# A change to a kernel

A Trainium2 kernel in raw Bass. Each change is traced through the code before it is run; then its result is given, and at the end why.

## The inputs

The reference program's inputs, by name, type and shape:

~~~text
x: float32 [8, 128, 128]
ctx_768: float32 [8, 77, 96]
L0_xattn_q_w: float32 [128, 128]
L0_xattn_q_b: float32 [128]
L0_xattn_kv_w: float32 [96, 256]
L0_xattn_kv_b: float32 [256]
L0_xattn_proj_w: float32 [128, 128]
L0_xattn_proj_b: float32 [128]
L0_ffn_norm_scale: float32 [128]
L0_ffn_wg: float32 [128, 16]
L0_ffn_bg: float32 [16]
L0_ffn_w1: float32 [16, 128, 256]
L0_ffn_b1: float32 [16, 256]
L0_ffn_w2: float32 [16, 128, 128]
L0_ffn_b2: float32 [16, 128]
L1_xattn_Wq: float32 [128, 1024]
L1_xattn_Wk: float32 [96, 1024]
L1_xattn_Wv: float32 [96, 1024]
L1_xattn_Wo: float32 [1024, 128]
L1_xattn_bo: float32 [128]
L1_ffn_Wr: float32 [128, 8]
L1_ffn_br: float32 [8]
L1_ffn_W1: float32 [8, 128, 512]
L1_ffn_b1: float32 [8, 512]
L1_ffn_W2: float32 [8, 512, 128]
L1_ffn_b2: float32 [8, 128]
~~~

## The kernel

This version passes the check below. Parts that the changes do not touch are left out, as marked.

~~~python
from contextlib import ExitStack
import numpy as np
import concourse.bass as bass
from concourse import mybir
ALU = mybir.AluOpType
ACT = mybir.ActivationFunctionType
F32 = mybir.dt.float32
I32 = mybir.dt.int32
U32 = mybir.dt.uint32
AX_X = mybir.AxisListType.X
B = 8
T = 128
D = 128
M = 77
DC = 96
NH = 16
HD = (8, 64)
NG = 4
GH = NH // NG
GM = GH * M
E = (16, 8)
TOPK = (4, 1)
REGION = 8
UNIT = (2, 1)
CAND = tuple(REGION // u for u in UNIT)
UNITS = tuple(B * TOPK[n] // UNIT[n] + E[n] for n in range(2))
# ... lines 27 to 33 stand in the diff
RING = 4
TURNS = tuple(UNITS[n] // DEPTH[n] for n in range(2))
STORES = tuple(DEPTH[n] * TURNS[n] // RING for n in range(2))
LAG_H, LAG_HS, LAG_Y = (2, 1), 3, (4, 2)
C_ID = 0
C_LT = C_ID + 128
C_ONE = C_LT + 128
C_IOTA = C_ONE + 128
C_HEAD = C_IOTA + 48
C_RB = C_HEAD + 4
C_PL = C_RB + 16
C_PL_W = 3 + 16
C_NH = C_PL + 2 * C_PL_W
C_ALL = C_NH + 1
def shape_constants():
    c = np.zeros((128, C_ALL), np.float32)
    p = np.arange(128)
    c[:, C_ID:C_ID + 128] = np.eye(128)
    c[:, C_LT:C_LT + 128] = p[:, None] < p[None, :]
    c[:, C_ONE:C_ONE + 128] = 1
    c[:, C_IOTA:C_IOTA + 48] = np.arange(48)
    c[:, C_HEAD:C_HEAD + 4] = (p[:, None] % 32) // 8 == np.arange(4)[None, :]
    c[:, C_RB:C_RB + 16] = np.arange(16) * REGION * 128
    for layer in range(2):
        o = C_PL + layer * C_PL_W
        e, t = p // CAND[layer], p % CAND[layer]
        c[:, o] = 128 * UNIT[layer] * t
        c[:, o + 1] = REGION * e + UNIT[layer] * t - REGION * E[layer]
        c[:, o + 2] = e
        c[:, o + 3:o + 3 + E[layer]] = 128 * UNIT[layer] * (e[:, None] < np.arange(E[layer])[None, :])
    c[:, C_NH] = -0.5
    return c
BANK = ({"xnT": "M", "pv": "OOOO", "oT": "M", "logits": "M", "proj": "M", "rank": "M"},
        {"xT": "M", "q": "M", "xnT": "O", "pv": "OMMO", "oT": "O", "logits": "O", "proj": "M", "rank": "O"})
def plan_banks():
# ... lines 69 to 72 left out
    for n in range(2):
        use(f"T{n}", "k0", n)
# ... lines 75 to 78 left out
    for n in range(2):
        use(f"T{n}", "q0", n)
# ... lines 81 to 133 left out
    def base(layer):
        for n in range(2):
            use(f"T{n}", "gT", layer, n)
        for n in range(2):
            use(f"T{n}", "b2", layer, n)
    def loop(layer):
        for bank, share in LOOP_SHARE.items():
# ... lines 141 to 144 left out
    for n in range(16):
        use(f"S{n % 4}", "k1", n)
# ... lines 147 to 161 left out
def build(nc, x, ctxT, cst, q_w, q_b, kv_w, kv_b, proj_w, proj_b, norm_s, wg, bg, wp0, b2_0,
# ... lines 163 to 167 left out
    with ExitStack() as ctx:
        def sb(name, shape, dt=F32):
            return ctx.enter_context(nc.sbuf_tensor(name, shape, dt))
        def sem(name):
            return ctx.enter_context(nc.semaphore(name))
        bank = {n: ctx.enter_context(nc.psum_tensor(f"bank_{n}", [128, 512], F32))
                for n in ("S0", "S1", "S2", "S3", "T0", "T1", "O", "M")}
        filled = {n: sem(f"filled_{n}") for n in bank}
        freed = {n: sem(f"freed_{n}") for n in bank}
        C = sb("C", [128, C_ALL])
        ident = C[:, C_ID:C_ID + 128]
        before = C[:, C_LT:C_LT + 128]
        ones = C[:, C_ONE:C_ONE + 128]
        X = sb("X", [128, B, D])
        XB = sb("XB", [128, B, D])
        XR = sb("XR", [128, B, D])
        XF = sb("XF", [128, B, D])
        XN = sb("XN", [128, B, D])
        X2 = sb("X2", [128, B, D])
        XA = sb("XA", [128, B, D])
        ctx_sb = sb("ctx_sb", [DC, B * M])
        qw_sb = sb("qw_sb", [128, 128])
        qb_sb = sb("qb_sb", [128, 1])
        kvw_sb = sb("kvw_sb", [DC, 256])
        kvb_sb = sb("kvb_sb", [128, 2])
        pw_sb = sb("pw_sb", [128, 128])
        pb_sb = sb("pb_sb", [128, 128])
        ns_sb = sb("ns_sb", [128, 128])
        wg_sb = sb("wg_sb", [128, 16])
        bg_sb = sb("bg_sb", [128, 16])
        b20_sb = sb("b20_sb", [16, 128])
        Wq_sb = sb("Wq_sb", [128, 1024])
        Wk_sb = sb("Wk_sb", [DC, 1024])
        Wv_sb = sb("Wv_sb", [DC, 1024])
        Wo_sb = sb("Wo_sb", [128, 8, 128])
        bo_sb = sb("bo_sb", [128, 128])
        Wr_sb = sb("Wr_sb", [128, 8])
# ... lines 205 to 214 stand in the diff
        w0 = shared[:, 0:DEPTH[0] * WCOL[0]].rearrange("p (u c) -> p u c", c=WCOL[0])
        w1 = shared[:, 0:DEPTH[1] * WCOL[1]].rearrange("p (u c) -> p u c", c=WCOL[1])
        XT1 = sb("XT1", [128, 128])
        QT1 = sb("QT1", [128, 2, 8, 128])
        XT0 = QT1[:, 0, :, :].rearrange("p c t -> p (c t)")
        scratch = sb("scratch", [128, 2 * NG * GM])
        P = scratch[:].rearrange("p (s g c) -> p s g c", s=2, g=NG)
        PT = sb("PT", [M, NG, GH * 128])
        negmax = sb("negmax", [128, NG, GH])
        recip = sb("recip", [128, NG, NH])
        OS = sb("OS", [128, 2, NH * 64])
        OT = sb("OT", [128, 8, 128])
        XNT = sb("XNT", [128, 128])
        zeros = sb("zeros", [128, 128])
        warm = sb("warm", [128, 512], mybir.dt.bfloat16)
        st6 = sb("st6", [128, B, 6])
        mv = sb("mv", [128, B, 2])
        var_eps = sb("var_eps", [128, B])
        rstd = sb("rstd", [128, B])
        rms = sb("rms", [128, B])
        rrms = sb("rrms", [128, B])
        lg = sb("lg", [128, 16])
        top8 = sb("top8", [128, 8])
        idx8 = sb("idx8", [128, 8], U32)
        vdif = sb("vdif", [128, B, 8])
        vexp = sb("vexp", [128, B, 8])
        vsum = sb("vsum", [128, B])
        vrec = sb("vrec", [128, B])
        gates = sb("gates", [128, B, 4])
        hot = sb("hot", [128, B, 4, 16])
        mask = sb("mask", [128, B, 16])
        mcum = sb("mcum", [128, B, 16])
        posm = sb("posm", [128, 16])
        prod = sb("prod", [128, 4, 16])
        slot_f = sb("slot_f", [128, B, 4])
        slot_u = sb("slot_u", [128, B, 4], U32)
        gfp = sb("gfp", [128, B, 4, 16])
        gf = sb("gf", [128, B, 16])
        mexp = sb("mexp", [128, 64])
        act_c = sb("act_c", [128, 1])
        act_bc = sb("act_bc", [128, 128])
        pos_c = sb("pos_c", [128, 1])
        ohj = sb("ohj", [128, 48])
        table = sb("table", [1, 96], I32)
        region_shift = sb("region_shift", [128, 16])
        red = sb("red", [128, B, 4])
        yslot = sb("yslot", [128, B, 4], U32)
        gfT = sb("gfT", [16, B * 128])
        G = sb("G", [128, 2, 4, 128])
        xin = sb("xin", [128, 8, 128])
        xeT = sb("xeT", [128, 8, 128])
        ha, hb, th, hu = (scratch[:, 512 * n:512 * n + 512].rearrange("p (u t) -> p u t", u=4) for n in range(4))
        hs = sb("hs", [128, 8, 128])
        h1 = (ha, hb)
        yo = sb("yo", [128, 8, 128])
        ld_x = [sem(f"ld_x{n}") for n in range(2)]
        ld_a = sem("ld_a")
        ld_b = sem("ld_b")
        ld_c = sem("ld_c")
        dve_step = sem("dve_step")
        pool_step = sem("pool_step")
        ones_v = sem("ones_v")
# ... lines 277 to 282 stand in the diff
        ln_stats = sem("ln_stats")
        ln_rstd = sem("ln_rstd")
        xa_ready = [sem(f"xa_ready_{n}") for n in ("dve", "pool")]
        exp_done = sem("exp_done")
        rt_stats = sem("rt_stats")
        rt_rstd = sem("rt_rstd")
        xn_ready = sem("xn_ready")
        vdif_ready = sem("vdif_ready")
        vexp_ready = sem("vexp_ready")
        mask_ready = sem("mask_ready")
        slot_ready = sem("slot_ready")
        scattered = [sem(f"scattered{n}") for n in range(2)]
        gf_ready = sem("gf_ready")
        mexp_ready = sem("mexp_ready")
        act_ready = sem("act_ready")
        ohj_ready = sem("ohj_ready")
        yslot_ready = sem("yslot_ready")
        base_ready = sem("base_ready")
        gathered = [sem(f"gathered{n}") for n in range(2)]
        combined = sem("combined")
        x_in = [[sem(f"x_in{n}_{q}") for q in range(RING)] for n in range(2)]
        w_in = [[sem(f"w_in{n}_{q}") for q in range(DEPTH[n])] for n in range(2)]
        bias_up = sem("bias_up")
        th_ready = sem("th_ready")
        hs_ready = sem("hs_ready")
        y_out = [[sem(f"y_out{n}_{half}") for half in range(2)] for n in range(2)]
        ha_ready = sem("ha_ready")
        hu_ready = sem("hu_ready")
        out_done = sem("out_done")
        def J(b, *what):
            return job[(b, *what)]
        def pvjob(layer, b, g):
# ... lines 315 to 317 left out
        def tbank(q):
            return f"T{q % 2}"
# ... lines 320 to 326 left out
        def unit_count(layer, i, d, q, ring=1):
# ... lines 328 to 362 left out
        def _(sp):
# ... lines 364 to 375 left out
            for n in range(2):
                sp.wait_ge(freed[f"T{n}"], J(f"T{n}", "k0", n))
                cols = slice(4 * M * n, 4 * M * (n + 1))
                for g in range(NG):
                    sp.dma_start(KF0[32 * g:32 * g + 32, GH * g:GH * g + GH, cols],
                                 KX0[32 * g:32 * g + 32, :, cols]).then_inc(keys_spread[n], 16)
            sp.wait_ge(zero_set, 1)
            xz = xs_dram[0:REGION * E[0] * 128, :].rearrange("(e r p) d -> r p e d", r=REGION, p=128)
            for r in range(REGION):
                sp.dma_start(xz[r], zeros[:, None, :].to_broadcast([128, E[0], D])).then_inc(zeroed[r], 16)
            sp.dma_start(xs_dram[REGION * E[0] * 128:rows, :].rearrange("(u p) d -> p u d", p=128),
                         zeros[:, None, :].to_broadcast([128, 2, D])).then_inc(zeroed[REGION], 16)
# ... lines 388 to 399 left out
                        if first and p == 0:
                            sp.wait_ge(scattered[layer], 16 * B * TOPK[layer])
                            sp.wait_ge(zeroed[REGION], 16)
                        load_tokens(sp, layer, i, p, first)
                    where = at(layer, p, 1, first, last)
                    if where:
                        load_weights(sp, layer, i, *where, first)
                expert_loop(sp, step, layer, 1)
            for n in range(2):
                for half in range(2):
                    sp.wait_ge(y_out[n][half], 16 * STORES[n])
            sp.wait_ge(out_done, 16 * B)
        @block.gpsimd
        def _(pool):
            steps = [0]
            def link(ins):
                steps[0] += 1
                ins.then_inc(pool_step, 1)
                pool.wait_ge(pool_step, steps[0])
            nc.gpsimd.memset(zeros[:], 0.0).then_inc(zero_set, 1)
            nc.gpsimd.memset(V0[:], 1.0).then_inc(ones_v, 1)
            nc.gpsimd.memset(KF0[:, 0:8, :], 0.0).then_inc(keys_zeroed, 1)
            def rsqrt_eps(dst, tmp, src, n):
                link(nc.gpsimd.tensor_scalar(tmp, src, EPS, None, ALU.add))
                return nc.gpsimd.tensor_tensor(dst, tmp, C[:, C_NH:C_NH + 1].to_broadcast([128, n]) if n > 1 else C[:, C_NH:C_NH + 1], ALU.pow)
            pool.wait_ge(ld_a, LD_A)
            pool.wait_ge(ln_stats, 1)
            rsqrt_eps(rstd[:], var_eps[:], mv[:, :, 1], B).then_inc(ln_rstd, 1)
            pool.wait_ge(ln_rstd, 1)
            for b in range(4, B):
                nc.gpsimd.tensor_scalar(XA[:, b, :], X[:, b, :], mv[:, b, 0:1], rstd[:, b:b + 1],
                                        ALU.subtract, ALU.mult).then_inc(xa_ready[1], 1)
# ... lines 432 to 437 stand in the diff
                    link(rsqrt_eps(rstd[:, b:b + 1], var_eps[:, b:b + 1], mv[:, b, 1:2], 1))
                    link(nc.gpsimd.tensor_scalar(rms[:, b:b + 1], mv[:, b, 1:2], rstd[:, b:b + 1], rstd[:, b:b + 1],
                                                 ALU.mult, ALU.mult))
                    rsqrt_eps(rrms[:, b:b + 1], var_eps[:, b:b + 1], rms[:, b:b + 1], 1).then_inc(rt_rstd, 1)
                else:
                    rsqrt_eps(rstd[:, b:b + 1], var_eps[:, b:b + 1], mv[:, b, 1:2], 1).then_inc(rt_rstd, 1)
            def scatter(layer, b):
                pool.wait_ge(slot_ready, layer * B + b + 1)
                if layer == 0:
                    pool.wait_ge(zeroed[b], 16)
                for k in range(TOPK[layer]):
                    nc.gpsimd.indirect_dma_start(
                        out=xs_dram, out_offset=bass.IndirectOffsetOnAxis(ap=slot_u[:, b, k:k + 1], axis=0),
                        in_=XN[:, b, :], in_offset=None).then_inc(scattered[layer], 16)
            def gather(layer, b):
                if b >= 2:
                    pool.wait_ge(combined, layer * B + b - 1)
                for k in range(TOPK[layer]):
                    nc.gpsimd.indirect_dma_start(
                        out=G[:, b % 2, k, :], out_offset=None, in_=ys_dram[layer],
                        in_offset=bass.IndirectOffsetOnAxis(ap=yslot[:, b, k:k + 1], axis=0))\
                        .then_inc(gathered[b % 2], 16)
            def ln_pow(b):
                pool.wait_ge(ln_stats, b + 2)
                rsqrt_eps(rstd[:, b:b + 1], var_eps[:, b:b + 1], mv[:, b, 1:2], 1).then_inc(ln_rstd, 1)
            for b in range(B + 2):
                if 0 <= b - 1 < B:
                    route_rstd(0, b - 1)
                if 0 <= b - 2 < B:
                    scatter(0, b - 2)
            def expert_steps(layer):
                def step(i, p, first, last):
# ... lines 470 to 483 left out
            for half in range(2):
                pool.wait_ge(y_out[0][half], 16 * STORES[0])
            nc.gpsimd.memset(V1[:, :, :, HD[1]:HD[1] + 1], 1.0).then_inc(ones_v, 1)
# ... lines 487 to 504 left out
            for half in range(2):
                pool.wait_ge(y_out[1][half], 16 * STORES[1])
# ... lines 507 to 510 left out
        def _(act):
            act.dma_start(C[:], cst).then_inc(ld_a, 16)
# ... lines 513 to 515 left out
            def copy_out(bk, n, dst, src, func=ACT.Copy, **kw):
                act.wait_ge(filled[bk], n)
                nc.scalar.activation(dst, src, func, **kw).then_inc(freed[bk], 1)
            act.wait_ge(ld_a, LD_A)
            act.wait_ge(ones_v, 1)
            for n in range(2):
                bk = ("O", "M")[n]
                copy_out(bk, J(bk, "v0", n), V0[:, 4 * n:4 * n + 4, :, 0:8],
                         bank[bk][0:M, :].rearrange("p (b h d) -> p b h d", b=4, h=NH))
            copy_out("S0", J("S0", "xT0", 0), XT0[:, 0:512], bank["S0"][:])
            copy_out("T0", J("T0", "q0", 0), QT0[:, 0:512], bank["T0"][:], ACT.Identity, bias=qb_sb[:, 0:1])
            def exps(layer, b, g):
                act.wait_ge(freed[f"S{g}"], J(f"S{g}", "scores", layer, b, g))
                pg = P[:, b % 2, g, :]
                nc.scalar.activation(pg, pg, ACT.Exp, scale=float(HD[layer]) ** -0.5).then_inc(exp_done, 1)
            def pT_out(layer, b, g):
# ... lines 532 to 537 left out
                bk = f"T{g % 2}"
                copy_out(bk, J(bk, "pT", layer, b, g), PT[:, g, :], bank[bk][0:M, :])
            def xT_out(b):
                if b > 0:
                    act.wait_ge(filled["M"], J("M", "q", b - 1, 1))
                copy_out("M", J("M", "xT", b), XT1[:], bank["M"][:, 0:128])
            def q_out(b, n):
                if b >= 2:
                    act.wait_ge(filled["S3"], J("S3", "scores", 1, b - 2, 3))
                copy_out("M", J("M", "q", b, n), QT1[:, b % 2, 4 * n:4 * n + 4, :],
                         bank["M"][:, :].rearrange("p (c t) -> p c t", c=4))
            def oT_out(layer, b, n):
                bk, done = BANK[layer]["oT"], BANK[layer]["proj"]
                if b > 0:
                    act.wait_ge(filled[done], J(done, "proj", layer, b - 1))
                elif layer:
                    act.wait_ge(filled["M"], J("M", "proj", 0, B - 1))
                if layer:
                    copy_out(bk, J(bk, "oT", layer, b, n), OT[:, 4 * n:4 * n + 4, :],
                             bank[bk][:].rearrange("p (c t) -> p c t", c=4))
                else:
                    copy_out(bk, J(bk, "oT", layer, b, n), OT[:, 0, :], bank[bk][:, 0:128],
                             ACT.Identity, bias=kvb_sb[:, 1:2])
            def xnT_out(layer, b):
                bk, done = BANK[layer]["xnT"], BANK[layer]["logits"]
                if b > 0:
                    act.wait_ge(filled[done], J(done, "logits", layer, b - 1))
                elif layer:
                    act.wait_ge(filled["M"], J("M", "logits", 0, B - 1))
                copy_out(bk, J(bk, "xnT", layer, b), XNT[:], bank[bk][:, 0:128])
            def gate_exps(layer, b):
                act.wait_ge(vdif_ready, layer * B + b + 1)
                w = (4, 8)[layer]
# ... lines 571 to 580 stand in the diff
                for b in range(B + 2):
                    now, following, last, routed = b < B, b + 1 < B, 0 <= b - 1 < B, 0 <= b - 2 < B
                    if now:
                        pT_out(0, b, 0)
                    if routed:
                        xnT_out(0, b - 2)
                    if not now:
                        k1_out(8 * (b - B), 2)
                    if now:
                        pT_out(0, b, 1)
                    if following:
                        exps(0, b + 1, 0)
                    if last:
                        oT_out(0, b - 1, 0)
                    if not now:
                        k1_out(8 * (b - B) + 2, 2)
                    if now:
                        pT_out(0, b, 2)
                    if following:
                        exps(0, b + 1, 1)
                    if routed:
                        gate_exps(0, b - 2)
                    if not now:
                        k1_out(8 * (b - B) + 4, 4)
                    if now:
                        pT_out(0, b, 3)
                    if following:
                        exps(0, b + 1, 2)
                        exps(0, b + 1, 3)
            def attention_1():
                for g in range(NG):
                    exps(1, 0, g)
                for b in range(B + 2):
                    now, following, last, routed = b < B, b + 1 < B, 0 <= b - 1 < B, 0 <= b - 2 < B
                    if now:
                        pT_out(1, b, 0)
                    if following:
                        xT_out(b + 1)
                    if now:
                        pT_out(1, b, 1)
                    if last:
                        oT_out(1, b - 1, 0)
                    if following:
                        q_out(b + 1, 0)
                        q_out(b + 1, 1)
                    if now:
                        pT_out(1, b, 2)
                    if last:
                        oT_out(1, b - 1, 1)
                    if following:
                        exps(1, b + 1, 0)
                    if now:
                        pT_out(1, b, 3)
                    if following:
                        exps(1, b + 1, 1)
                    if routed:
                        xnT_out(1, b - 2)
                        gate_exps(1, b - 2)
                    if following:
                        exps(1, b + 1, 2)
                        exps(1, b + 1, 3)
            def gT_out(layer):
                for n in range(2):
                    bk = f"T{n}"
# ... lines 645 to 650 stand in the diff
                def step(i, p, first, last):
                    if not last:
                        before_it = at(layer, p, RING, first, False)
                        if before_it:
                            hbk = hbank(before_it[1])
                            act.wait_ge(filled[hbk], unit_use(hbk, layer, i, *before_it))
                        tb = tbank(p)
                        act.wait_ge(filled[tb], unit_use(tb, layer, i, 0, p))
                        x0 = unit * (p % RING)
                        nc.scalar.activation(xeT[:, x0:x0 + unit, :],
                                             bank[tb][:, 0:w].rearrange("p (u t) -> p u t", u=unit), ACT.Copy)\
                            .then_inc(freed[tb], 1)
                    where = at(layer, p, LAG_H[layer], first, last)
                    if layer == 0 and where:
                        d, q = where
                        s2 = slice(2 * (q % 2), 2 * (q % 2) + 2)
                        act.wait_ge(ha_ready, unit_count(0, i, d, q))
                        nc.scalar.activation(th[:, s2, :], ha[:, s2, :], ACT.Tanh, scale=ALPHA / 2)\
                            .then_inc(th_ready, 1)
                    where = at(layer, p, LAG_Y[layer], first, last)
                    if where:
                        d, q = where
                        yb, r = ybank(q), q % RING
                        half = r // 2
                        if layer == 0 and q % 2 == 0 and (not first or q >= RING):
                            act.wait_ge(y_out[0][half], 16 * unit_count(0, i, d, q, RING) - 16)
                        act.wait_ge(filled[yb], unit_use(yb, layer, i, d, q))
                        nc.scalar.activation(yo[:, unit * r:unit * r + unit, :],
                                             bank[yb][:, 0:w].rearrange("p (u t) -> p u t", u=unit),
                                             ACT.Copy, scale=(0.5, 1.0)[layer]).then_inc(freed[yb], 1)
                        if q % 2 == 1:
                            for written in (q - 1, q):
                                act.wait_ge(freed[ybank(written)], unit_use(ybank(written), layer, i, d, written))
                            act.dma_start(
                                ys_dram[layer][bass.ds(i * (DEPTH[layer] * w) + (DEPTH[layer] * d + q - 1) * w, 2 * w), :]
                                .rearrange("(u p) d -> p u d", p=128),
                                yo[:, 2 * half * unit:2 * (half + 1) * unit, :]).then_inc(y_out[layer][half], 16)
                            if layer == 1 and not (last and q + 1 >= DEPTH[layer]) and not (first and q + 1 < RING):
                                act.wait_ge(y_out[layer][1 - half], 16 * unit_count(layer, i, d, q + 1, RING) - 16)
# ... lines 690 to 692 left out
            for n in range(16):
                bk = f"S{n % 4}"
                b, half = n // 2, n % 2
                copy_out(bk, J(bk, "v1", n), V1[:, b, 8 * half:8 * half + 8, 0:64],
# ... lines 697 to 707 left out
        def _(dve):
# ... lines 709 to 722 left out
            def keys_out(n):
                bk = f"T{n}"
                dve.wait_ge(filled[bk], J(bk, "k0", n))
                for j in range(GH):
                    ins = nc.vector.tensor_scalar(KX0[:, j, 308 * n:308 * n + 308], bank[bk][:, 0:308],
                                                  kvb_sb[:, 0:1], C[:, C_HEAD + j:C_HEAD + j + 1], ALU.add, ALU.mult)
# ... lines 729 to 732 left out
            for b in range(4):
                nc.vector.tensor_scalar(XA[:, b, :], X[:, b, :], mv[:, b, 0:1], rstd[:, b:b + 1],
                                        ALU.subtract, ALU.mult).then_inc(xa_ready[0], 1)
            keys_out(1)
            dve.wait_ge(filled["S1"], J("S1", "xT0", 1))
            nc.vector.tensor_copy(XT0[:, 512:1024], bank["S1"][:]).then_inc(freed["S1"], 1)
            dve.wait_ge(filled["T1"], J("T1", "q0", 1))
            nc.vector.tensor_scalar(QT0[:, 512:1024], bank["T1"][:], qb_sb[:, 0:1], None, ALU.add)\
                .then_inc(freed["T1"], 1)
            def shift(layer, b, g):
                bk = f"S{g}"
                sc = bank[bk][:, 0:GM].rearrange("p (h m) -> p h m", h=GH)
                dve.wait_ge(filled[bk], J(bk, "scores", layer, b, g))
                link(nc.vector.tensor_reduce(negmax[:, g, :], sc, AX_X, ALU.max, negate=True))
                tb = f"T{g % 2}"
                if b >= 2:
                    dve.wait_ge(filled[tb], J(tb, "pT", layer, b - 2, g))
                elif layer:
                    dve.wait_ge(filled[tb], J(tb, "pT", 0, B - 2 + b, g))
                nc.vector.tensor_tensor(P[:, b % 2, g, :].rearrange("p (h m) -> p h m", h=GH), sc,
                                        negmax[:, g, :, None].to_broadcast([128, GH, M]), ALU.add)\
                    .then_inc(freed[bk], 1)
            def pv_out(layer, b, g):
                bk, n = pvjob(layer, b, g)
                d = HD[layer]
                heads = GH if layer else NH
                o = bank[bk][:, 0:heads * (d + 1)].rearrange("p (h e) -> p h e", h=heads)
                dve.wait_ge(filled[bk], n)
                link(nc.vector.reciprocal(recip[:, g, 0:heads], o[:, :, d]))
                if b > 1:
                    ob = BANK[layer]["oT"]
                    dve.wait_ge(filled[ob], J(ob, "oT", layer, b - 2, layer))
# ... lines 765 to 772 stand in the diff
                                        ALU.mult).then_inc(freed[bk], 1)
            def proj_out(layer, b):
                bk = BANK[layer]["proj"]
                dve.wait_ge(filled[bk], J(bk, "proj", layer, b))
                if layer == 0:
                    dve.wait_ge(xb_ready, b + 1)
                base = XB[:, b, :]
                ins = nc.vector.tensor_tensor(XR[:, b, :], bank[bk][:, 0:128], base, ALU.add)
                ins.then_inc(freed[bk], 1)
                dve.wait_ge(freed[bk], J(bk, "proj", layer, b))
                stats(XR[:, b, :], b).then_inc(rt_stats, 1)
            def normed(layer, b):
                dve.wait_ge(rt_rstd, layer * B + b + 1)
                if layer == 0:
                    link(nc.vector.tensor_scalar(XF[:, b, :], XR[:, b, :], mv[:, b, 0:1], rstd[:, b:b + 1],
                                                 ALU.subtract, ALU.mult))
                    nc.vector.scalar_tensor_tensor(XN[:, b, :], XF[:, b, :], rrms[:, b:b + 1], ns_sb[:],
                                                   ALU.mult, ALU.mult).then_inc(xn_ready, 1)
                else:
                    nc.vector.tensor_scalar(XN[:, b, :], XR[:, b, :], mv[:, b, 0:1], rstd[:, b:b + 1],
                                            ALU.subtract, ALU.mult).then_inc(xn_ready, 1)
            def choose(layer, b):
                e, k = E[layer], TOPK[layer]
                bk = BANK[layer]["logits"]
                dve.wait_ge(filled[bk], J(bk, "logits", layer, b))
                nc.vector.tensor_tensor(lg[:, 0:e], bank[bk][:, 0:e], br_l[layer][:, 0:e], ALU.add)\
                    .then_inc(freed[bk], 1)
                dve.wait_ge(freed[bk], J(bk, "logits", layer, b))
                link(nc.vector.max(top8[:], lg[:, 0:e]))
                link(nc.vector.max_index(idx8[:], top8[:], lg[:, 0:e]))
                src = top8[:, 0:4] if layer == 0 else lg[:, 0:8]
                nc.vector.tensor_scalar(vdif[:, b, 0:(4, 8)[layer]], src, top8[:, 0:1], None, ALU.subtract)\
                    .then_inc(vdif_ready, 1)
                link(nc.vector.tensor_tensor(hot[:, b, 0:k, 0:e],
                                             C[:, None, C_IOTA:C_IOTA + e].to_broadcast([128, k, e]),
                                             idx8[:, 0:k, None].to_broadcast([128, k, e]), ALU.is_equal))
# ... lines 809 to 818 left out
            def place(layer, b):
# ... lines 820 to 823 left out
                nc.vector.tensor_tensor(posm[:, 0:e], bank[bk][:, 0:e], C[:, C_RB:C_RB + e], ALU.add)\
                    .then_inc(freed[bk], 1)
                dve.wait_ge(freed[bk], n)
                link(nc.vector.tensor_tensor(prod[:, 0:k, 0:e], hot[:, b, 0:k, 0:e],
                                             posm[:, None, 0:e].to_broadcast([128, k, e]), ALU.mult))
                link(nc.vector.tensor_reduce(slot_f[:, b, 0:k], prod[:, 0:k, 0:e], AX_X, ALU.add))
                nc.vector.tensor_copy(slot_u[:, b, 0:k], slot_f[:, b, 0:k]).then_inc(slot_ready, 1)
            def combine(layer, b):
                k = TOPK[layer]
                dst = (X2, X)[layer]
# ... lines 834 to 837 left out
                for j in range(k):
                    ins = nc.vector.scalar_tensor_tensor(dst[:, b, :], G[:, b % 2, j, :], gates[:, b, j:j + 1],
                                                         XR[:, b, :] if j == 0 else dst[:, b, :], ALU.mult, ALU.add)
# ... lines 841 to 905 left out
            def tables(layer):
# ... lines 907 to 911 left out
                nc.vector.tensor_copy(mexp[:].rearrange("p (e t) -> p e t", t=cand),
                                      mcum[:, B - 1, 0:e, None].to_broadcast([128, e, cand]))\
# ... lines 914 to 916 left out
                if k > 1:
                    link(nc.vector.tensor_tensor(gates[:, :, 0:k], vexp[:, :, 0:k],
                                                 vrec[:, :, None].to_broadcast([128, B, k]), ALU.mult))
# ... lines 920 to 922 left out
                nc.vector.tensor_tensor(act_c[0:nc_, :], bank["O"][0:nc_, 0:1], C[0:nc_, o:o + 1], ALU.is_gt)\
                    .then_inc(freed["O"], 1)
                dve.wait_ge(freed["O"], J("O", "count", layer))
                nc.vector.tensor_scalar(act_bc[0:nc_, :], C[0:nc_, C_ONE:C_ONE + 128], act_c[0:nc_, :], None, ALU.mult)\
# ... lines 927 to 930 left out
                nc.vector.tensor_scalar(ohj[0:nc_, 0:nt], C[0:nc_, C_IOTA:C_IOTA + nt], pos_c[0:nc_, :],
# ... lines 932 to 938 left out
                nc.vector.tensor_tensor(region_shift[:, 0:e], bank["M"][:, 0:e], C[:, C_RB:C_RB + e], ALU.subtract)\
                    .then_inc(freed["M"], 1)
                dve.wait_ge(freed["M"], J("M", "start", layer))
                for b in range(B):
                    ins = nc.vector.tensor_tensor(gfp[:, b, 0:k, 0:e], hot[:, b, 0:k, 0:e],
                                                  region_shift[:, None, 0:e].to_broadcast([128, k, e]), ALU.mult)
# ... lines 945 to 950 left out
                for b in range(B):
                    ins = nc.vector.tensor_tensor(gfp[:, b, 0:k, 0:e], hot[:, b, 0:k, 0:e],
                                                  gates[:, b, 0:k, None].to_broadcast([128, k, e]), ALU.mult)
# ... lines 954 to 958 left out
            def base(layer):
                for n in range(2):
                    bk = f"T{n}"
# ... lines 962 to 969 left out
            def expert_steps(layer):
                def step(i, p, first, last):
# ... lines 972 to 982 left out
                    if scaled:
                        d, q = scaled
                        number = unit_count(0, i, d, q)
                        m2, r = slice(2 * (q % 2), 2 * (q % 2) + 2), q % RING
# ... lines 987 to 989 left out
                    if hidden:
                        dh, qh = hidden
                        hbk = hbank(qh)
                        s2 = slice(2 * (qh % 2), 2 * (qh % 2) + 2)
                        h = bank[hbk][:, :].rearrange("p (half u t) -> p half u t", half=2, u=2)
# ... lines 995 to 1022 left out
        def _(pe):
# ... lines 1024 to 1031 left out
            keep_clock(bank["T0"], WARM[0])
            pe.wait_ge(ld_a, LD_A)
            for n in range(2):
                bk = f"T{n}"
                o = use(bk, J(bk, "k0", n))
                nc.tensor.matmul(o[:, 0:308], kvw_sb[:, 0:128], ctx_sb[:, 308 * n:308 * n + 308],
                                 start=True, stop=True).then_inc(filled[bk], 1)
            for n in range(2):
                bk = ("O", "M")[n]
                o = use(bk, J(bk, "v0", n))
                for c in range(4):
                    b = 4 * n + c
                    ins = nc.tensor.matmul(o[0:M, 128 * c:128 * c + 128], ctx_sb[:, M * b:M * b + M],
                                           kvw_sb[:, 128:256], start=True, stop=True)
                ins.then_inc(filled[bk], 1)
            for n in range(2):
                bk = f"S{n}"
                o = use(bk, J(bk, "xT0", n))
                keep_clock(o, WARM[1])
                for c in range(4):
                    pe.wait_ge(xa_ready[n], c + 1)
                    ins = nc.tensor.transpose(o[:, 128 * c:128 * c + 128], XA[:, 4 * n + c, :], ident)
                ins.then_inc(filled[bk], 1)
            for n in range(2):
                bk = f"T{n}"
                o = use(bk, J(bk, "q0", n))
                keep_clock(o, WARM[2])
                pe.wait_ge(freed[f"S{n}"], J(f"S{n}", "xT0", n))
                nc.tensor.matmul(o[:], qw_sb[:], XT0[:, 512 * n:512 * n + 512], start=True, stop=True)\
                    .then_inc(filled[bk], 1)
            def scores(layer, b, groups=range(NG)):
                if layer == 0 and b % 4 == 0 and groups[0] == 0:
                    pe.wait_ge(freed[f"T{b // 4}"], J(f"T{b // 4}", "q0", b // 4))
                    pe.wait_ge(keys_spread[b // 4], 16 * NG)
# ... lines 1066 to 1071 stand in the diff
                    o = use(f"S{g}", J(f"S{g}", "scores", layer, b, g))
                    if layer == 0:
# ... lines 1074 to 1084 stand in the diff
                o = use(bk, J(bk, "pT", layer, b, g))
                if layer == 0:
                    keep_clock(o, WARM[3])
                pe.wait_ge(exp_done, S_OFF[layer] + NG * b + g + 1)
                for j in range(GH):
                    ins = nc.tensor.transpose(o[0:M, 128 * j:128 * j + 128], P[:, b % 2, g, M * j:M * j + M], ident)
                ins.then_inc(filled[bk], 1)
            def pv(layer, b, g):
                bk, n = pvjob(layer, b, g)
                if layer or g == 0:
                    use(bk, n)
                if layer == 0 and b == 0 and g == 0:
                    for m in range(2):
                        pe.wait_ge(freed[("O", "M")[m]], J(("O", "M")[m], "v0", m))
                if layer == 1 and b == 0 and g == 0:
                    pe.wait_ge(ones_v, 2)
                    for m in range(4):
                        pe.wait_ge(freed[f"S{m}"], J(f"S{m}", "v1", 12 + m))
                tb = f"T{g % 2}"
# ... lines 1104 to 1110 stand in the diff
                                           v[:, b, h, :], start=True, stop=True)
                if layer or g == NG - 1:
                    ins.then_inc(filled[bk], 1)
            def tail_clock(o, layer, b, lag):
                if layer and b + lag >= B:
                    keep_clock(o, WARM[4])
            def outT(layer, b, n):
                bk = BANK[layer]["oT"]
                o = use(bk, J(bk, "oT", layer, b, n))
                tail_clock(o, layer, b, 1)
                for g in (range(2 * n, 2 * n + 2) if layer else (0,)):
                    pk, done = pvjob(layer, b, g)
                    pe.wait_ge(freed[pk], done)
                if layer:
                    for c in range(4):
                        cc = 4 * n + c
                        ins = nc.tensor.transpose(o[:, 128 * c:128 * c + 128], OS[:, b % 2, 128 * cc:128 * cc + 128],
                                                  ident)
                else:
                    ins = nc.tensor.transpose(o[:, 0:128], OS[:, b % 2, 0:128], ident)
                ins.then_inc(filled[bk], 1)
            def proj(layer, b):
                bk, tk = BANK[layer]["proj"], BANK[layer]["oT"]
                o = use(bk, J(bk, "proj", layer, b))
                tail_clock(o, layer, b, 1)
                pe.wait_ge(freed[tk], J(tk, "oT", layer, b, layer))
                if layer == 0:
                    if b == 0:
                        pe.wait_ge(ld_b, LD_B)
                    ins = nc.tensor.matmul(o[:, 0:128], OT[:, 0, :], pw_sb[:], start=True, stop=True)
                else:
                    for c in range(8):
# ... lines 1143 to 1170 left out
                nc.tensor.transpose(o[:, 0:128], XA[:, b, :], ident).then_inc(filled["M"], 1)
# ... lines 1172 to 1179 left out
            def k1(start, count):
                pe.wait_ge(ld_c, LD_C)
                for n in range(start, start + count):
                    bk = f"S{n % 4}"
                    c, half = n // 2, n % 2
                    o = use(bk, J(bk, "k1", n))
                    nc.tensor.matmul(o[:, 0:308], Wk_sb[:, 128 * c:128 * c + 128],
                                     ctx_sb[:, 308 * half:308 * half + 308], start=True, stop=True)\
                        .then_inc(filled[bk], 1)
            def attention_0():
                for b in range(B + 2):
# ... lines 1191 to 1198 left out
                    if not now:
                        k1(8 * (b - B), 2)
# ... lines 1201 to 1205 left out
                    if not now:
                        k1(8 * (b - B) + 2, 2)
# ... lines 1208 to 1213 left out
                    if not now:
                        k1(8 * (b - B) + 4, 4)
# ... lines 1216 to 1268 left out
            def tables(layer):
# ... lines 1270 to 1274 left out
                keep_clock(ps, WARM[5])
# ... lines 1276 to 1279 left out
                keep_clock(ps, WARM[5])
                pe.wait_ge(act_ready, layer + 1)
                nc.tensor.matmul(ps[0:n, 0:1], C[0:n, C_LT:C_LT + n], act_c[0:n, :], start=True, stop=True)\
                    .then_inc(filled["O"], 1)
                use("O", J("O", "table", layer))
                keep_clock(ps, WARM[5])
                pe.wait_ge(ohj_ready, layer + 1)
                nc.tensor.matmul(ps[0:1, 0:nt], C[0:n, o + 1:o + 2], ohj[0:n, 0:nt], start=True, stop=True)
                nc.tensor.matmul(ps[0:1, nt:2 * nt], C[0:n, o + 2:o + 3], ohj[0:n, 0:nt], start=True, stop=True)\
                    .then_inc(filled["O"], 1)
                ps = use("M", J("M", "start", layer))
                nc.tensor.matmul(ps[:, 0:e], act_bc[0:n, :], C[0:n, o + 3:o + 3 + e], start=True, stop=True)\
                    .then_inc(filled["M"], 1)
            def base(layer):
                e = E[layer]
                for m in range(2):
                    ps = use(f"T{m}", J(f"T{m}", "gT", layer, m))
# ... lines 1297 to 1299 left out
                    ins.then_inc(filled[f"T{m}"], 1)
                for m in range(2):
                    ps = use(f"T{m}", J(f"T{m}", "b2", layer, m))
# ... lines 1303 to 1306 left out
                    ins.then_inc(filled[f"T{m}"], 1)
# ... lines 1308 to 1310 left out
            def expert_steps(layer):
                unit = UNIT[layer]
                def step(i, p, first, last):
                    if not last:
                        tb = tbank(p)
                        pe.wait_ge(freed[tb], unit_use(tb, layer, i, 0, p) - 1)
                        if first and p == 0:
                            keep_clock(bank[tb], WARM[6])
# ... lines 1319 to 1357 left out
            for n in range(16):
                bk = f"S{n % 4}"
                b, half = n // 2, n % 2
                o = use(bk, J(bk, "v1", n))
                nc.tensor.matmul(o[0:M, :], ctx_sb[:, M * b:M * b + M], Wv_sb[:, 512 * half:512 * half + 512],
# ... lines 1363 to 1374 left out
def kernel(x, ctx_768, L0_xattn_q_w, L0_xattn_q_b, L0_xattn_kv_w, L0_xattn_kv_b, L0_xattn_proj_w, L0_xattn_proj_b,
# ... lines 1376 to 1386 left out
    arrays = {
        "x": a(x),
        "ctxT": a(ctx_768).reshape(B * M, DC).T,
# ... lines 1390 to 1393 left out
        "kv_b": a(L0_xattn_kv_b).reshape(2, 128).T,
# ... lines 1395 to 1415 left out
    out = nc.dram_tensor("out_dram", (B, T, D), F32, kind="ExternalOutput").ap()
# ... lines 1417 to 1419 left out
~~~

## The check

Each version is built for the chip and then run in the instruction-level simulator with its race detector on. The run must end, and the outputs must be finite and agree with the reference within bounds. A version can fail by a data race, a semaphore race, a deadlock, NaN or inf, wrong values, a read of memory that it has not written, or a refusal by the build. The simulator fills memory that was never written with NaN and refuses most reads of bytes that still belong to an earlier tile.

## Change 1, to the kernel above

~~~diff
--- before.py
+++ after.py
@@ -27,7 +27,7 @@
 FF = (128, 512)
 WCOL = (2 * 128 + 128 + 2, 512 + 512 + 4)
 EPS = 1e-5
-WARM = (12, 2, 1, 1, 3, 2, 10)
+WARM = (12, 2, 1, 0, 3, 2, 10)
 LIMIT = 7.0
 ALPHA = 1.702
 DEPTH = (8, 4)
@@ -205,10 +205,13 @@
         br_sb = sb("br_sb", [128, 8])
         b21_sb = sb("b21_sb", [8, 128])
         wr_l, br_l, b2_l = (wg_sb, Wr_sb), (bg_sb, br_sb), (b20_sb, b21_sb)
-        QT0 = sb("QT0", [128, B * T])
-        KX0 = sb("KX0", [128, GH, B * M])
-        V0 = sb("V0", [M, B, NH, HD[0] + 1])
-        K1 = sb("K1", [128, 8, B * M])
+        keys1 = sb("keys1", [128, 8 * 2 * B * M])
+        K1 = keys1[:].rearrange("p (c k m) -> p c k m", c=8, k=2)
+        a0, a1, a2 = GH * B * M, GH * B * M + B * T, GH * B * M + B * T + B * NH * (HD[0] + 1)
+        assert a2 <= 4 * 2 * B * M
+        KX0 = keys1[:, 0:a0].rearrange("p (j c) -> p j c", j=GH)
+        QT0 = keys1[:, a0:a1]
+        V0 = keys1[0:M, a1:a2].rearrange("p (b h d) -> p b h d", b=B, h=NH)
         shared = sb("shared", [128, max([B * NH * (HD[1] + 1), NH * B * M] + [DEPTH[n] * WCOL[n] for n in range(2)])])
         V1 = shared[0:M, 0:B * NH * (HD[1] + 1)].rearrange("p (b h d) -> p b h d", b=B, h=NH)
         KF0 = shared[:, 0:NH * B * M].rearrange("p (h c) -> p h c", h=NH)
@@ -277,6 +280,7 @@
         zero_set = sem("zero_set")
         warm_ready = sem("warm_ready")
         keys_zeroed = sem("keys_zeroed")
+        keys1_zeroed = sem("keys1_zeroed")
         keys_spread = [sem(f"keys_spread{n}") for n in range(2)]
         zeroed = [sem(f"zeroed{n}") for n in range(REGION + 1)]
         xb_ready = sem("xb_ready")
@@ -432,6 +436,7 @@
             pool.wait_ge(ld_b, LD_B)
             for b in range(B):
                 nc.gpsimd.tensor_tensor(XB[:, b, :], X[:, b, :], pb_sb[:], ALU.add).then_inc(xb_ready, 1)
+            nc.gpsimd.memset(K1[:, 4:8, :, :], 0.0).then_inc(keys1_zeroed, 1)
             def route_rstd(layer, b):
                 pool.wait_ge(rt_stats, layer * B + b + 1)
                 if layer == 0:
@@ -571,10 +576,17 @@
                 nc.scalar.activation(vexp[:, b, 0:w], vdif[:, b, 0:w], ACT.Exp,
                                      accum_out=vsum[:, b:b + 1]).then_inc(vexp_ready, 1)
             def k1_out(start, count):
+                if start == 0:
+                    act.wait_ge(keys1_zeroed, 1)
                 for n in range(start, start + count):
                     bk = f"S{n % 4}"
                     c, half = n // 2, n % 2
-                    copy_out(bk, J(bk, "k1", n), K1[:, c, 308 * half:308 * half + 308], bank[bk][:, 0:308])
+                    act.wait_ge(filled[bk], J(bk, "k1", n))
+                    for k in range(2):
+                        r = slice(64 * k, 64 * k + 64)
+                        ins = nc.scalar.activation(K1[r, c, k, 308 * half:308 * half + 308], bank[bk][r, 0:308],
+                                                   ACT.Copy)
+                    ins.then_inc(freed[bk], 1)
             def attention_0():
                 for g in range(NG):
                     exps(0, 0, g)
@@ -645,6 +657,11 @@
                     copy_out(bk, J(bk, "gT", layer, n), gfT[0:E[layer], 512 * n:512 * n + 512],
                              bank[bk][0:E[layer], :])
             attention_0()
+            for k in range(2):
+                r = slice(64 * (1 - k), 64 * (1 - k) + 64)
+                ins = nc.scalar.activation(K1[r, 0:4, k, :], C[r, None, C_IOTA:C_IOTA + 1].to_broadcast([64, 4, B * M]),
+                                           ACT.Copy)
+            ins.then_inc(keys1_zeroed, 1)
             def expert_steps(layer):
                 unit = UNIT[layer]
                 w = 128 * unit
@@ -765,8 +782,7 @@
                 elif layer:
                     dve.wait_ge(filled["M"], J("M", "oT", 0, B - 2 + b, 0))
                 if layer:
-                    h0 = 8 * (g // 2) + g % 2
-                    dst = OS[:, b % 2, :].rearrange("p (h d) -> p h d", d=64)[:, h0:h0 + 7:2, :]
+                    dst = OS[:, b % 2, 256 * g:256 * g + 256].rearrange("p (h d) -> p h d", d=64)
                 else:
                     dst = OS[:, b % 2, 0:128].rearrange("p (h d) -> p h d", d=8)
                 nc.vector.tensor_tensor(dst, o[:, :, 0:d], recip[:, g, 0:heads, None].to_broadcast([128, heads, d]),
@@ -1066,6 +1082,7 @@
                 if layer == 1:
                     pe.wait_ge(freed["M"], J("M", "q", b, groups[-1] // 2))
                     if b == 0:
+                        pe.wait_ge(keys1_zeroed, 2)
                         for n in range(4):
                             pe.wait_ge(freed[f"S{n}"], J(f"S{n}", "k1", 12 + n))
                 for g in groups:
@@ -1074,11 +1091,9 @@
                         ins = nc.tensor.matmul(o[:, 0:GM], QT0[:, T * b:T * b + T],
                                                KF0[:, GH * g:GH * g + GH, M * b:M * b + M], start=True, stop=True)
                     else:
-                        r = slice(64 * (g % 2), 64 * (g % 2) + 64)
-                        for j in range(GH):
-                            c = GH * (g // 2) + j
-                            ins = nc.tensor.matmul(o[:, M * j:M * j + M], QT1[r, b % 2, c, :],
-                                                   K1[r, c, M * b:M * b + M], start=True, stop=True)
+                        for c in (2 * g, 2 * g + 1):
+                            ins = nc.tensor.matmul(o[:, 2 * M * (c % 2):2 * M * (c % 2 + 1)], QT1[:, b % 2, c, :],
+                                                   K1[:, c, :, M * b:M * b + M], start=True, stop=True)
                     ins.then_inc(filled[f"S{g}"], 1)
             def probsT(layer, b, g):
                 bk = f"T{g % 2}"
@@ -1104,7 +1119,7 @@
                 pe.wait_ge(freed[tb], J(tb, "pT", layer, b, g))
                 d = HD[layer] + 1
                 for j in range(GH):
-                    h = 8 * (g // 2) + 2 * j + g % 2 if layer else GH * g + j
+                    h = GH * g + j
                     c = j if layer else h
                     v = (V0, V1)[layer]
                     ins = nc.tensor.matmul(bank[bk][:, d * c:d * c + d], PT[:, g, 128 * j:128 * j + 128],
~~~

### Trace

1. The hunks in order.
 - `WARM[3]` goes from 1 to 0; it is the layer-0 `keep_clock` count in `probsT`.
 - `QT0`, `KX0`, `V0` and the old `K1` become views of one `keys1` tensor of 8·2·616 = 9856 floats. `K1` is now [128, 8, 2, 616].
 - New semaphore `keys1_zeroed`.
 - Pool: memset of `K1[:, 4:8]` after the `XB` adds.
 - ACT `k1_out`: a wait, and two half-partition copies in place of one.
 - ACT after `attention_0()`: zeroes half of the rows of chunks 0..3.
 - DVE `pv_out`: new layer-1 `OS` columns.
 - PE `scores`: a new wait, and two full-height matmuls per group in place of four.
 - PE `pv`: new head index.

2. `keep_clock(o, WARM[3])` with 0. Its body is left out (lines 1024 to 1031). The transposes that follow write the bank themselves and carry the `filled` increment, so the printed lines need no warm-up matmul.

3. Layout of `keys1`. a0 = 4·616 = 2464, a1 = 3488, a2 = 3488 + 8·16·9 = 4640, and 4·1232 = 4928, so the assert holds. A chunk c of `K1` covers 1232c to 1232c+1231. `KX0` lies under chunks 0 and 1. `QT0` (2464..3487) lies under chunk 2. `V0` (3488..4639) lies under chunks 2 and 3. Chunks 4..7 start at 4928 and overlap nothing old. The views are sliced with the ranks they had before.

4. Space. Before, these four took 1024 + 2464 + 1152 + 4928 = 9568 floats; now 9856, which is 1152 bytes more. Adding the printed tensors: X to XA 7168; C 491; `ctx_sb` 616; small weights `qw_sb` to `b20_sb` 931; Wq, Wk, Wv, Wo 4096; `bo_sb` to `b21_sb` 272; `keys1` 9856; `shared` 9856; XT1 and QT1 2176; scratch 2464; PT 2048; negmax and recip 80; OS and OT 3072; XNT, zeros and warm 512; statistics and routing from `st6` to `yslot` 2274; `gfT`, G, xin, xeT, hs, yo 6144. The sum is 52056 floats, 208224 bytes. The Trainium skill's SBUF page gives 224 − 16, about 208 KiB usable, about 212,800 bytes. That leaves about 4,600 bytes, and rounding each small tensor up to 32 bytes would cost well under that. It fits.

5. Pool memset of chunks 4..7. Does it strike live bytes? It begins at float 4928, past a2. It has no wait in front of it beyond those for `XB`, so it cannot block. It increments `keys1_zeroed` to 1. ACT's `k1_out(0, 2)` runs `act.wait_ge(keys1_zeroed, 1)`. The calls come at b = 8 (n = 0..1, 2..3, 4..7) and b = 9 (n = 8..15), so the writes of chunks 4..7 follow the memset.

6. Can two increments meet that wait? ACT's own increment stands after `attention_0()`, later in ACT's program than the wait, so only Pool's can satisfy 1. PE's wait for 2 needs both. No ambiguity remains.

7. ACT overwriting `KX0` with n = 0..3 at b = 8. Readers are the SP DMAs counted by `keys_spread[n]`. PE waits `keys_spread[b // 4]` for 16·NG = 64, the full count, before scores(0,0) and scores(0,4). ACT has by then passed `exps(0, 7, g)`, which waits on `freed[S]` from DVE, which waited on `filled[S]` from PE. All eight DMAs have therefore finished, and DVE's writes of `KX0` came before them.

8. Overwriting `QT0` and `V0` with n = 4..7. Is pv(0,7,·) finished? Some of PE's order in `attention_0` is left out, but ACT's is printed: at b = 8, `oT_out(0, 7, 0)` runs before `k1_out(4, 4)`. It waits on `filled` from outT(0,7,0), whose PE code does `pe.wait_ge(freed[pk], done)` for the pv job. DVE's `pv_out` releases that after waiting for the pv matmuls. So every V0 read is over. The scores reads of `QT0` for b = 7 ended before `exps(0, 7, ·)`. ACT's path orders this.

9. The late zeroing. k = 0 takes rows 64..127 and k = 1 rows 0..63, while `k1_out` writes rows 64k..64k+63 for k. The two sets are complementary, so every byte of chunks 0..3 is written, over columns 0..615. The input is column `C_IOTA`, np.arange(48)[0] = 0, so the value is 0. Input and output both start at partition 0 or 64 with 64 partitions, shapes [64, 4, 616]. ScalarE reads SBUF here, which is legal. It follows step 8 on ACT, so the stale V0 and QT0 are dead. Only the last instruction increments; the PSUM page calls ScalarE's queue strict FIFO, and the memory written by each is disjoint.

10. `k1_out` counts. Per n there is one `filled` wait and one `freed` increment, on the second copy; the first copy reads the other 64 partitions of the same bank, ahead in ACT's FIFO. J values are unchanged.

11. Layer-1 scores. Group g uses c = 2g and 2g+1. Output columns are 154·(c%2) to 154·(c%2)+153, inside 308. The moving operand is [128, 2, 77], 154 columns, below 512; stationary is [128, 128]. Column block j = 2(c%2) + k holds rows of head 2c + k = 4g + j, because zero rows cancel the other head. For g = 0: heads 0, 1, 2, 3; g = 3: c = 6, 7, heads 12..15. Finite Q times zero adds nothing.

12. Are the Q chunks ready? `groups[-1] // 2` gives n = 0 for g ≤ 1, where c ≤ 3; n = 1 for g ≥ 2, where c ≥ 4. `q_out` n writes chunks 4n..4n+3. The old dependency still covers the new chunks. Reuse of a `QT1` slot waits on scores (1, b−2, 3), the last group.

13. K1 ready for b = 0: `keys1_zeroed` 2 and `freed[S]` for k1 12..15. ACT's zeroing needs nothing from scores(1,0), so no cycle forms.

14. Head order downstream. `pv` uses h = 4g + j with V1 and the PT block j; `pv_out` puts it at 256g + 64j = 64h. outT n transposes chunks 4n..4n+3, heads 8n..8n+7, and waits for groups 2n and 2n+1, exactly those heads. For layer 0, h = 4g + j as before.

15. Weighing. No step leaves a fault. The riskiest access is ACT's write of chunks 2 and 3 over `V0` while layer-0 attention drains; `oT_out(0, b - 1, 0)` standing before `k1_out(8 * (b - B) + 4, 4)` closes it. The remaining doubt is in the left-out lines, chiefly `keep_clock` with 0. The forecast is a pass.

Verdict before the run: it passes the check (chance of passing: 90 in 100).

### Result

The version passed the check.

## Why change 1 passed

A near version failed with a data race:

~~~text
RaceCondition: Serialization hazard (Pool instruction with Q7 core 4 writing SBUF partitions 64-79 then Pool instruction with Q7 core 0 writing SBUF partitions 64-79): the earlier instruction is Pool instruction #22 and engine Pool is only synchronized with Pool instructions through #10 when the current instruction issues; two Q7 cores both reading, or both writing, the same 16 SBUF partitions at the same time can corrupt data and hang the Pool engine (seen on trn2 hardware). Make the Pool engine wait for the earlier instruction's completion before it issues the current one.
Earlier instruction:
[cut]
~~~

From that version to this one:

~~~diff
--- before.py
+++ after.py
@@ -437,6 +437,5 @@
             for b in range(B):
                 nc.gpsimd.tensor_tensor(XB[:, b, :], X[:, b, :], pb_sb[:], ALU.add).then_inc(xb_ready, 1)
-            nc.gpsimd.memset(K1[64:128, 4:8, 0, :], 0.0)
-            nc.gpsimd.memset(K1[0:64, 4:8, 1, :], 0.0).then_inc(keys1_zeroed, 1)
+            nc.gpsimd.memset(K1[:, 4:8, :, :], 0.0).then_inc(keys1_zeroed, 1)
             def route_rstd(layer, b):
                 pool.wait_ge(rt_stats, layer * B + b + 1)
@@ -578,4 +577,6 @@
                                      accum_out=vsum[:, b:b + 1]).then_inc(vexp_ready, 1)
             def k1_out(start, count):
+                if start == 0:
+                    act.wait_ge(keys1_zeroed, 1)
                 for n in range(start, start + count):
                     bk = f"S{n % 4}"
~~~

The easiest place to break is Pool's zeroing of chunks 4 to 7, right after eight `XB` adds that nothing makes Pool wait for. The hazard is stated by the message: two Q7 cores must not both write the same 16 partitions at once. The message's core numbers show that cores are counted from the operand's start partition.

The near version zeroed two halves. `nc.gpsimd.memset(K1[64:128, 4:8, 0, :], 0.0)` starts at partition 64, so its core 0 writes 64-79. An add that starts at partition 0 has core 4 writing 64-79. The message names exactly that: core 4 in Pool instruction #22, then core 0, with Pool synchronized only through #10. The later one is that memset, the only printed Pool operand that starts at partition 64, and #22 is likely an `XB` add; the bytes differ, but the partitions are shared.

`nc.gpsimd.memset(K1[:, 4:8, :, :], 0.0).then_inc(keys1_zeroed, 1)` starts at partition 0 over 128 partitions, so every core keeps the partitions it had in the adds. The price is that it now covers bytes that ACT's `k1_out` writes; in the near version the two wrote different halves. `act.wait_ge(keys1_zeroed, 1)` at `start == 0` orders them, ahead of the first copy into chunk 4 (n = 8).

On a chip. No chip run of this version is shown, and a pass in the simulator leaves that open.

The trace in hindsight. The forecast named step 8 as the riskiest place, but the near version broke at Pool's memset. Step 5 checked that memset's bytes and waits, and never asked which Q7 core serves which partitions beside the preceding adds, so that risk closed unseen. Its order against ACT was closed correctly in steps 5 and 6.

False in step 5: "It has no wait in front of it beyond those for `XB`". Pool also passes waits for `ld_a`, `ln_stats` and `ln_rstd`, and the one in `link`, first. Step 3's "The views are sliced with the ranks they had before" holds for `QT0`, `KX0` and `V0` but is false for `K1`, which goes from three dimensions to four. Recounted, the 208224 bytes and the about 4,600 left hold.

Step 2 rested on the left-out `keep_clock`, and step 8 partly on the left-out `pvjob`. The pass settles both for the simulator.

To carry over. When a Pool memset is added next to other unwaited Pool instructions, check that its operand starts at the same partition as theirs, so that no 16 partitions pass from one Q7 core to another; if it is widened to do so, check the wait for the bytes it newly shares.
